# A change to a kernel

A Trainium2 kernel in raw Bass. Each change is traced through the code before it is run; then its result is given, and at the end why.

## The inputs

The reference program's inputs, by name, type and shape:

~~~text
x: float32 [16, 128, 128]
ctx_2048: float32 [16, 128, 256]
itok_Bx1_68_817: int32 [16, 1]
mask_BxS2_if0: int32 [16, 128]
mask_BxS2_fk1: float32 [16, 128]
g_xattn: float32 [4]
g_ffn: float32 [4]
L0_xattn_b: float32 [128]
L0_ffn_Wg: float32 [8, 128]
L0_ffn_bg: float32 [8]
L0_ffn_W1: float32 [8, 512, 128]
L0_ffn_b1: float32 [8, 512]
L0_ffn_W3: float32 [8, 512, 128]
L0_ffn_b3: float32 [8, 512]
L0_ffn_W2: float32 [8, 128, 512]
L0_ffn_b2: float32 [8, 128]
L1_xattn_W_in: float32 [128, 128]
L1_xattn_b_in: float32 [128]
L1_xattn_g_res: float32 [128]
L1_xattn_g_init: float32 [256]
L1_ffn_w1_w: float32 [512, 128]
L1_ffn_w1_s: float32 [512]
L1_ffn_w2_w: float32 [512, 128]
L1_ffn_w2_s: float32 [512]
L1_ffn_h1_w: float32 [512, 512]
L1_ffn_h1_s: float32 [512]
L1_ffn_h2_w: float32 [512, 512]
L1_ffn_h2_s: float32 [512]
L1_ffn_w3_w: float32 [128, 512]
L1_ffn_w3_s: float32 [128]
L2_xattn_W_src: float32 [256, 256]
L2_xattn_b_src: float32 [256]
L2_xattn_W_tgt: float32 [128, 128]
L2_xattn_b_tgt: float32 [128]
L2_xattn_W_out: float32 [128, 256]
L2_xattn_b_out: float32 [128]
L2_ffn_Wg: float32 [128, 8]
L2_ffn_bg: float32 [8]
L2_ffn_W1: float32 [8, 128, 512]
L2_ffn_b1: float32 [8, 512]
L2_ffn_W2: float32 [8, 512, 128]
L2_ffn_b2: float32 [8, 128]
L2_ffn_gamma: float32 [128]
L2_ffn_beta: float32 [128]
L3_xattn_w_qkv: float32 [384, 128]
L3_xattn_w_proj: float32 [128, 128]
L3_xattn_b_proj: float32 [128]
L3_ffn_router_w: float32 [128, 8]
L3_ffn_router_b: float32 [8]
L3_ffn_we_gate: float32 [8, 128, 128]
L3_ffn_we_up: float32 [8, 128, 128]
L3_ffn_we_down: float32 [8, 128, 128]
~~~

## The kernel

This version passes the check below. Parts that the changes do not touch are left out, as marked.

~~~python
from contextlib import ExitStack
import numpy as np
import concourse.bass as bass
from concourse import mybir
F32 = mybir.dt.float32
F32R = mybir.dt.float32r
I32 = mybir.dt.int32
U32 = mybir.dt.uint32
ALU = mybir.AluOpType
ACT = mybir.ActivationFunctionType
AX = mybir.AxisListType
NBAT = 16
# ... lines 13 to 23 left out
CP_COLS = [("ident", 128), ("tri", 128), ("dec", 128), ("iota", 128), ("ones", 128), ("iop", 1),
           ("kx", 1), ("qx", 1), ("before", 128), ("ecol", 128), ("first", 8), ("i128", 1), ("i32", 1)]
def places(cols):
    at, out = 0, {}
    for name, n in cols:
        out[name] = (at, at + n)
        at += n
    return out, at
WSP, WSN = places(WS_COLS)
VCP, VCN = places(VC_COLS)
BRP, BRN = places(BR_COLS)
CPP, CPN = places(CP_COLS)
# ... lines 36 to 69 left out
class Kernel:
    def __init__(self, nc, ctx, A, out):
# ... lines 72 to 76 left out
        self.SA, self.SB = (ctx.enter_context(nc.psum_tensor(f"banks{i}", [128, 1024], F32)) for i in range(2))
        self.PS = [t[:, 512 * i:512 * i + 512] for t in (self.SA, self.SB) for i in range(2)] + \
                  [ctx.enter_context(nc.psum_tensor(f"bank{i}", [128, 512], F32)) for i in range(4, 8)]
# ... lines 80 to 86 left out
        self.VC = sb(ctx, "VC", [128, VCN])
        self.BR = sb(ctx, "BR", [128, BRN])
        self.CP = sb(ctx, "CP", [128, CPN])
        self.RAW = sb(ctx, "RAW", [128, 2, RAWN])
        self.TG = sb(ctx, "TG", [128, 8])
        self.MK = sb(ctx, "MK", [128, NBAT])
        self.W = sb(ctx, "WGT", [128, 2, 16])
        self.PI = sb(ctx, "PI", [128, 2, 16], U32)
        self.Y = sb(ctx, "Y", [128, 3, 128])
        self.ST = sb(ctx, "ST", [128, 9, 32])
        self.RS = sb(ctx, "RS", [128, 9, 8])
        self.HALF = sb(ctx, "HALF", [128, 8])
        self.EXPB = sb(ctx, "EXPB", [128, 16])
        self.GB = sb(ctx, "GB", [128, 2, 128])
        self.ident = self.cp("ident")
        self.raw_in = [self.sig("raw0_loaded"), self.sig("raw1_loaded")]
        self.raw_freed = {}
    def sb(self, stack, name, shape, dt=F32):
        return stack.enter_context(self.nc.sbuf_tensor(name, shape, dt))
    def features(self, stack, tag):
        self.XTh, self.XTl = (self.sb(stack, f"XT{n}{tag}", [128, 2048], F32R) for n in "hl")
    def cp(self, n):
        return self.CP[:, CPP[n][0]:CPP[n][1]]
    def vc(self, n, i=0, k=1):
        a = VCP[n][0]
        return self.VC[:, a + i:a + i + k]
    def br(self, n):
        return self.BR[:, BRP[n][0]:BRP[n][1]]
    def ws(self, hi, n, a=0, b=None):
        s, e = WSP[n]
        return (self.WSh if hi else self.WSl)[:, s + a:(s + b if b is not None else e)]
    def wt(self, n, a=0, b=None):
        s, e = WSP[n]
        return self.WS[:, s + a:(s + b if b is not None else e)]
    def end_phase(self, counts):
        nc = self.nc
        self.phases += 1
        for e in (nc.tensor, nc.scalar, nc.vector, nc.gpsimd):
            e.drain().then_inc(self.phase_end.sem, 1)
        for e in (nc.tensor, nc.scalar, nc.vector, nc.gpsimd, nc.sync):
            e.wait_ge(self.phase_end.sem, 4 * self.phases)
        for name, n in counts.items():
            self.sig.done(name, n)
    def three(self, pe, out, ah, al, bh, bl, start=True, stop=True):
# ... lines 131 to 136 stand in the diff
        return i
    def sp_raw(self, i, src, n):
        sp = self.nc.sync
        if i >= 2:
            sp.wait_ge(*self.raw_freed[i - 2])
        sp.dma_start(self.RAW[:, i % 2, 0:n], src).then_inc(self.raw_in[i % 2].sem, 16)
    def raw(self, i):
        return self.RAW[:, i % 2, :]
    def raw_ready(self, i):
        return self.raw_in[i % 2](16 * (i // 2 + 1))
    def setup(self):
        nc, A, sig = self.nc, self.A, self.sig
        sp, act, dve, pool, pe = nc.sync, nc.scalar, nc.vector, nc.gpsimd, nc.tensor
        dv = self.dv
        self.SQ = SQ = self.sb(self.ctx, "SQ", [128, 4, NBAT])
        LI = self.sb(self.ctx, "LI", [128, NBAT], I32)
        CTX, X, BR, VC = self.CTX, self.X, self.BR, self.VC
        sp.dma_start(X[:, 0:4, :], A["x"][:, 0:4, :]).then_inc(sig("x0").sem, 16)
        sp.dma_start(self.CP[:, :], A["cpack"]).then_inc(sig("cp").sem, 16)
        act.dma_start(LI[:, :], A["lens"]).then_inc(sig("lens").sem, 16)
        act.dma_start(CTX[:, 0:4, :], A["ctx"][:, 0:4, :]).then_inc(sig("ctx0").sem, 16)
        act.dma_start(BR[:, :], A["brow"].to_broadcast([128, BRN])).then_inc(sig("br").sem, 16)
        pool.memset(self.HALF[:, :], -0.5)
        pool.memset(self.EXPB[:, :], float(np.exp(np.float64(1.0)))).then_inc(sig("consts").sem, 1)
        dve.wait_ge(*sig("lens")(16))
        dve.tensor_copy(SQ[:, 1, :], LI[:, :]).then_inc(sig("lens_f").sem, 1)
        pe.wait_ge(*sig("cp")(16))
        pe.wait_ge(*sig("lens_f")(1))
        pe.matmul(self.PS[7][:, 0:16], self.cp("tri"), SQ[:, 1, :], start=True, stop=True).then_inc(sig("ends").sem, 1)
    def dve_stats(self, slot, aps):
        dve, st = self.nc.vector, self.ST[:, slot, :]
        for i, ap in enumerate(aps):
            dve.bn_stats(st[:, 8 + 6 * i:14 + 6 * i], ap).then_inc(*self.dv.up())
        for i in range(len(aps)):
            dve.wait_ge(self.dv.sem, self.dv.n - len(aps) + 1 + i)
            ins = dve.bn_aggr(st[:, 2 * i:2 * i + 2], st[:, 8 + 6 * i:14 + 6 * i])
        ins.then_inc(self.sig("stats").sem, 1)
    def pool_rsqrt(self, n, slot, k, rms=False, over=1.0):
        pool, rs = self.nc.gpsimd, self.RS[:, slot, :]
        mul, add = (1.0 + LN_EPS, LN_EPS * LN_EPS) if rms else (over, over * LN_EPS)
        mv = self.ST[:, slot, 0:2 * k].rearrange("p (b c) -> p b c", c=2)
        pool.wait_ge(*self.sig("stats")(n))
        pool.tensor_scalar(rs[:, 0:k], mv[:, :, 1], mul, add, ALU.mult, ALU.add).then_inc(*self.po.up())
        pool.wait_ge(*self.po.now())
        pool.tensor_tensor(rs[:, 0:k], rs[:, 0:k], self.HALF[:, 0:k], ALU.pow).then_inc(self.sig("rsqrt").sem, 1)
    def dve_normal(self, n, slot, i, dst, src):
        dve = self.nc.vector
        dve.wait_ge(*self.sig("rsqrt")(n))
        return dve.tensor_scalar(dst, src, self.ST[:, slot, 2 * i:2 * i + 1], self.RS[:, slot, i:i + 1],
                                 ALU.subtract, ALU.mult)
    def pool_normal(self, n, slot, over, dst, src):
        pool, po, rs, mv = self.nc.gpsimd, self.po, self.RS[:, slot, :], self.ST[:, slot, 0:2]
        pool.wait_ge(*self.sig("stats")(n))
        pool.tensor_scalar(rs[:, 1:2], mv[:, 0:1], -1.0, 1.0, ALU.mult, ALU.mult).then_inc(*po.up())
        pool.tensor_scalar(rs[:, 0:1], mv[:, 1:2], over, over * LN_EPS, ALU.mult, ALU.add).then_inc(*po.up())
        pool.wait_ge(*po.now())
        pool.tensor_tensor(rs[:, 0:1], rs[:, 0:1], self.HALF[:, 0:1], ALU.pow).then_inc(*po.up())
# ... lines 194 to 199 stand in the diff
        self.NH = 128 // HD
        self.NG = self.NH // 4
        self.W = 128 * self.NG
        self.P = self.NH * NB // 8
        self.WO = 32 * self.NH
        sb = K.sb
        self.QT = sb(st, f"QT{tag}", [128, 4, self.W])
        self.NM = sb(st, f"NM{tag}", [128, 4, self.NH])
        self.NMT = sb(st, f"NMT{tag}", [self.NH, 2, 128])
        self.EE = sb(st, f"EE{tag}", [128, 2, 2 * self.P, 512])
        self.VV = sb(st, f"VV{tag}", [128, NV, self.WO])
        self.OT = sb(st, f"OT{tag}", [128, 2, self.WO + extra])
        self.ON = sb(st, f"ON{tag}", [128, 2, 160])
    def rows(self, ap):
        return ap.rearrange("p (h r) -> p h r", r=32)
    def constant_rows(self, eng, dst, n, col):
        one = self.K.cp("ones").unsqueeze(1).to_broadcast([128, n, 128])
        return eng.tensor_scalar(dst.rearrange("p (n k) -> p n k", k=128), one, col, 1.0, ALU.mult, ALU.mult)
    def init(self, eng, col):
        K = self.K
        eng.wait_ge(*K.sig("cp")(16))
        self.constant_rows(eng, self.QT[:, :, :].rearrange("p i w -> p (i w)"), 4 * self.NG, col).then_inc(K.sig("qc").sem, 1)
    def init_values(self):
        pool, K, HD, po = self.K.nc.gpsimd, self.K, self.HD, self.K.po
        pool.memset(self.VV[:, :, :], 0.0).then_inc(*po.up())
        pool.wait_ge(*po.now())
        v = self.VV[:, :, :].rearrange("p i (h r) -> p (i h) r", r=32)
        pool.memset(v[:, :, HD:HD + 1], 1.0).then_inc(K.sig("sums_made").sem, 1)
        pool.wait_ge(*K.sig("sums_made")(1))
    def act_values(self):
        act, K, HD, n = self.K.nc.scalar, self.K, self.HD, self.NV * self.WO // 128
        ones = K.cp("ones")
        act.activation(self.VV[:, :, :].rearrange("p i (n r) -> p (i n) r", r=128), ones.unsqueeze(1).to_broadcast([128, n, 128]),
                       ACT.Copy, scale=0.0).then_inc(*K.ac.up())
        act.wait_ge(*K.ac.now())
        v = self.VV[:, :, :].rearrange("p i (h r) -> p (i h) r", r=32)
        act.copy(v[:, :, HD:HD + 1], ones[:, 0:4 * n].unsqueeze(2)).then_inc(K.sig("sums_made").sem, 1)
    def counts(self):
        n, f = NBAT, NBAT * self.P
        return {"qc": 1, "sums_made": 1, "s1": f, "m1": f, "nm_turned": n, "nmt": n, "s2": f, "ee": f, "pv": n, "ot": n, "o_turned": n,
                "on": n, "part": self.parted} | {f"q{i}": 16 * 4 for i in range(4)} | {f"qm{i}": 16 * 4 for i in range(4)}
    parted = 0
    def fills(self, n):
        return self.P * n
    def places(self, p, i):
        if self.NB == 2:
            return [(2 * (p // 2) + i, 2 * (p % 2) + m // 2, m % 2) for m in range(4)]
        if self.NG == 2:
            return [(2 * (m // 2) + i, m % 2, 0) for m in range(4)]
        return [(2 * p + i, m, 0) for m in range(4)]
# ... lines 250 to 261 left out
    def sp_queries(self, b, src):
        return self.sp_rows(self.QT[0:128:self.step, b % 4, :], src, self.K.sig(f"q{b % 4}").sem)
    def sp_largest(self, b):
        sp, sig = self.K.nc.sync, self.K.sig
        sp.wait_ge(*sig("nmt")(b + 1))
        row = self.QT[31:128:32, b % 4, :]
        sp.dma_start(row.rearrange("u (g q) -> u g q", g=self.NG), self.NMT[:, b % 2, :]).then_inc(sig(f"qm{b % 4}").sem, 16)
    def queries_in(self, b):
        return self.K.sig(f"q{b % 4}")(16 * (b // 4 + 1))
    def largest_in(self, b):
        return self.K.sig(f"qm{b % 4}")(16 * (b // 4 + 1))
    def pool_values(self, slot, src, mult):
        pool = self.K.nc.gpsimd
        return pool.tensor_scalar(self.rows(self.VV[:, slot, :])[:, :, 0:self.HD],
                                  src.rearrange("p (h d) -> p h d", d=self.HD), mult, 1.0, ALU.mult, ALU.mult)
    def turn(self, T, src, n):
        pe = self.K.nc.tensor
        for g in range(n):
            ins = pe.transpose(T[:, 128 * g:128 * g + 128], src[:, 128 * g:128 * g + 128], self.K.ident)
        return ins
    def pe_largest(self, b, T):
        pe, sig = self.K.nc.tensor, self.K.sig
        pe.wait_ge(*sig("m1")(self.fills(b + 1)))
        return pe.transpose(T[0:self.NH, :], self.NM[:, b % 4, :], self.K.ident)
    def pe_scores(self, p, b1, moving, b3, keys):
        pe, sig, K = self.K.nc.tensor, self.K.sig, self.K
        do1, do3 = 0 <= b1 < NBAT, 0 <= b3 < NBAT
        n1, n3 = self.fills(b1) + p, self.fills(b3) + p
        if do1:
            if p == 0:
                pe.wait_ge(*self.queries_in(b1))
                self.pe_keys_in(b1)
            if n1 >= 1:
                pe.wait_ge(*sig("m1")(n1))
        if do3:
            if p == 0:
                pe.wait_ge(*self.largest_in(b3))
            if n3 >= 1:
                pe.wait_ge(*sig("ee")(n3))
        wide = 128 * self.NB
        for m in range(4):
            if self.NG == 2 and m == 2 and (do1 or do3):
                ins.then_inc(sig("part").sem, 1)
                self.parted += 1
                pe.wait_ge(*sig("part")(self.parted))
            if do1 and m % self.NB == 0:
                for i in range(2):
                    u, g, _ = self.places(p, i)[m]
                    r = slice(32 * u, 32 * u + 31)
                    out = K.SA[:, 512 * i + 128 * m:512 * i + 128 * m + wide]
                    if self.NB == 2:
                        out = out.rearrange("p (a k) -> p a k", a=2)
# ... lines 314 to 319 stand in the diff
                    u = (u + 2) % 4
                    r = slice(32 * u, 32 * u + 32)
                    ins = pe.matmul(K.SB[:, 512 * i + 128 * m:512 * i + 128 * m + 128], keys(kb, r, 128 * g),
                                    self.QT[r, b3 % 4, 128 * g:128 * g + 128], start=True, stop=True)
                if m == 3:
                    ins.then_inc(sig("s2").sem, 1)
    def pe_values(self, b, slots, h0, h1):
        pe, sig, NB = self.K.nc.tensor, self.K.sig, self.NB
        pe.wait_ge(*sig("ee")(self.fills(b + 1)))
        for g in range(h0 // 4, h1 // 4):
            for kb in range(NB):
                for u in range(4):
                    h = 4 * g + u
                    ins = pe.matmul(self.K.PS[4][32 * u:32 * u + 32, 128 * g:128 * g + 128],
                                    self.VV[:, slots[kb], 32 * h:32 * h + 32], self.weights(b, h, kb), start=(kb == 0),
                                    stop=(kb == NB - 1))
        return ins
    def pe_out(self, b, T):
        pe, sig = self.K.nc.tensor, self.K.sig
        pe.wait_ge(*sig("ot")(b + 1))
        self.turn(T, self.OT[:, b % 2, 0:self.WO], self.NH // 4).then_inc(sig("o_turned").sem, 1)
    def act_largest(self, b, T):
        act, sig = self.K.nc.scalar, self.K.sig
        act.wait_ge(*sig("nm_turned")(b + 1))
        if b >= 2:
            act.wait_ge(*self.largest_in(b - 2))
        return act.copy(self.NMT[:, b % 2, :], T[0:self.NH, :])
    def act_exp(self, b, p):
        act, sig = self.K.nc.scalar, self.K.sig
        if p == 0 and b >= 2:
            act.wait_ge(*sig("pv")(b - 1))
        act.wait_ge(*sig("s2")(self.fills(b) + p + 1))
        act.activation(self.EE[:, b % 2, 2 * p:2 * p + 2, :].rearrange("p i k -> p (i k)"), self.K.SB[:, :],
                       ACT.Exp).then_inc(sig("ee").sem, 1)
    def act_gather(self, b):
        act, sig = self.K.nc.scalar, self.K.sig
        act.wait_ge(*sig("pv")(b + 1))
        if b >= 2:
            act.wait_ge(*sig("o_turned")(b - 1))
        act.copy(self.OT[:, b % 2, 0:self.WO], self.K.PS[4][:, 0:self.WO]).then_inc(sig("ot").sem, 1)
    def dve_max(self, b, p):
        dve, sig, src = self.K.nc.vector, self.K.sig, self.K.SA[:, :]
        nm = self.NM[:, b % 4, :]
        if p == 0 and b >= 4:
            dve.wait_ge(*sig("nm_turned")(b - 3))
        if self.NB == 2:
            out = nm.rearrange("p (u g) -> p u g", u=4)[:, 2 * (p // 2):2 * (p // 2) + 2, 2 * (p % 2):2 * (p % 2) + 2]
            src = src.rearrange("p (i g k) -> p i g k", i=2, g=2)
        elif self.NG == 2:
            out = nm.rearrange("p (a i g) -> p i a g", a=2, i=2)
            src = src.rearrange("p (i a g k) -> p i a g k", i=2, a=2, g=2)
        else:
            out, src = nm[:, 8 * p:8 * p + 8], src.rearrange("p (m k) -> p m k", m=8)
        dve.wait_ge(*sig("s1")(self.fills(b) + p + 1))
        dve.tensor_reduce(out, src, AX.X, ALU.max, negate=True).then_inc(sig("m1").sem, 1)
    def dve_out(self, b, T):
        dve, sig, dv, NH, HD = self.K.nc.vector, self.K.sig, self.K.dv, self.NH, self.HD
        o3 = self.rows(T[:, 0:self.WO])
        on = self.ON[:, b % 2, :]
        rc = on[:, 128:128 + NH].unsqueeze(2)
        dve.wait_ge(*sig("o_turned")(b + 1))
        dve.reciprocal(rc, o3[:, :, HD:HD + 1]).then_inc(*dv.up())
        dve.wait_ge(*dv.now())
        dve.tensor_tensor(on[:, 0:128].rearrange("p (h d) -> p h d", d=HD), o3[:, :, 0:HD],
                          rc.to_broadcast([128, NH, HD]), ALU.mult).then_inc(sig("on").sem, 1)
    def pe_keys_in(self, b):
        raise NotImplementedError
class Heads0(Heads):
    def pe_keys_in(self, b):
        pe, sig = self.K.nc.tensor, self.K.sig
        pe.wait_ge(*sig(f"keys_in{b // 4}")(16))
        if b == 0:
            pe.wait_ge(*sig("key_masks")(16 * 4))
        if b % 4 == 0 and b >= 4:
            pe.wait_ge(*sig("key_masks")(16 * (b + 4)))
class Heads2(Heads):
    def pe_keys_in(self, b):
        pe, sig = self.K.nc.tensor, self.K.sig
        pe.wait_ge(*sig(f"keys_in{b % 4}")(16 * (b // 4 + 1)))
# ... lines 399 to 404 stand in the diff
        if b % 4 == 0:
            pe.wait_ge(*sig(f"context_in{b // 4}")(16))
class Attn0:
    LAST = NBAT + 3
    def __init__(self, K, st, early):
        self.K, self.early = K, early
        self.BMT = K.sb(st, "BMT0", [16, 2, 128])
        self.IT = K.sb(st, "IT0", [16, 1], I32)
        self.ITF = K.sb(st, "ITF0", [16, 1])
        self.B0 = K.sb(st, "B00", [16, 128])
        self.XN = K.sb(st, "XN0", [128, 2, 128])
        self.QC = K.sb(st, "QC0", [128, 2, 128])
        self.EQ, self.SC = (K.sb(st, n, [128, 512]) for n in ("EQ", "SC"))
        self.CB = self.UU = self.EQ
        self.MT = self.SC
        self.H = Heads0(K, st, "0", 8, 1, 4)
        self.KT = K.sb(st, "KT0", [128, 8, 512])
        self.keys_constant(K.nc.vector, 0)
    def keys_constant(self, eng, g):
        K = self.K
        if g < 2:
            eng.wait_ge(*K.sig("cp")(16))
        self.H.constant_rows(eng, self.KT[:, 4 * g:4 * g + 4, :].rearrange("p b k -> p (b k)"), 16, K.cp("kx")).then_inc(K.sig(f"kx{g}").sem, 1)
    def counts(self):
        n = NBAT
        return self.H.counts() | {"stats": n, "xn1": n, "x_turned": n, "qcc": n, "vv": n, "x_done": n,
                                  "key_masks": 16 * 16} | {f"kx{i}": 1 for i in range(2)} | \
            {"bm": 1, "itok": 16, "b0": 16} | {f"{n}{i}": 16 for n in ("x", "ctx") for i in range(1, 4)} | \
            {f"dep{n}": 4 for n in ("", "_eq", "_count", "_cb", "_sc", "_mix", "_mt", "_uu", "_sum", "_ms", "_rs")} | {f"keys_in{i}": 16 for i in range(4)}
    @staticmethod
    def stage(s):
        return (s - 1) // 3, (s - 1) % 3
    def sp_keys(self, g):
        K, sig, sp = self.K, self.K.sig, self.K.nc.sync
        if g < 2:
            sp.wait_ge(*sig(f"kx{g}")(1))
        else:
            sp.wait_ge(*sig("s2")(self.H.fills(4 * g - 4)))
        c = 4 * g % 8
        sp.dma_start(self.KT[0:128:4, c:c + 4, :], K.A["keys"][:, 4 * g:4 * g + 4, :]).then_inc(sig(f"keys_in{g}").sem, 16)
    def sp_masks(self, b0, b1):
        K, sig, sp = self.K, self.K.sig, self.K.nc.sync
        for u in range(4):
# ... lines 448 to 451 left out
        K, H, sig, sp = self.K, self.H, self.K.sig, self.K.nc.sync
# ... lines 453 to 488 left out
    def pe(self):
        K, H, sig, pe = self.K, self.H, self.K.sig, self.K.nc.tensor
        A, B, C = (K.PS[i][:, :] for i in (5, 6, 7))
        read_a, read_b, read_c = [], [], [sig("bidx")(1)]
        for s in range(0, self.LAST + 1):
            b1, b2, b3, b4 = s - 1, s - 2, s - 3, s - 4
            keys = lambda kb, r, c: self.KT[r, b3 % 8, c:c + 128]
            moving = lambda r, c: self.KT[r, b1 % 8, c:c + 128]
            H.pe_scores(0, b1, moving, b3, keys)
            if s < NBAT:
# ... lines 499 to 501 left out
                pe.transpose(A[:, 0:128], self.XN[:, s % 2, :], K.ident).then_inc(sig("x_turned").sem, 1)
# ... lines 503 to 513 left out
            H.pe_scores(1, b1, moving, b3, keys)
# ... lines 515 to 520 left out
            if 0 <= g < NGRP:
# ... lines 522 to 531 left out
                else:
                    pe.wait_ge(*sig("dep_mt")(g + 1))
                    pe.wait_ge(*sig("dep_uu")(g + 1))
                    for i in range(4):
                        c = slice(128 * i, 128 * i + 128)
# ... lines 537 to 541 left out
        K, H, sig, act = self.K, self.H, self.K.sig, self.K.nc.scalar
# ... lines 543 to 569 left out
        K, sig, dve, dv = self.K, self.K.sig, self.K.nc.vector, self.K.dv
# ... lines 571 to 579 left out
        K, H, sig, dve, dv = self.K, self.H, self.K.sig, self.K.nc.vector, self.K.dv
# ... lines 581 to 621 left out
        K, sig, dve, dv, SQ = self.K, self.K.sig, self.K.nc.vector, self.K.dv, self.K.SQ
# ... lines 623 to 629 left out
        K, sig, pool, po = self.K, self.K.sig, self.K.nc.gpsimd, self.K.po
# ... lines 631 to 646 left out
    def dve_depool_start(self, g):
        K, sig, dve, dv = self.K, self.K.sig, self.K.nc.vector, self.K.dv
        st, rs = K.ST[:, 4, :], K.RS[:, 4, :]
        cols = [(4 * g + i, slice(128 * i, 128 * i + 128)) for i in range(4)]
# ... lines 651 to 662 left out
        K, sig, dve, dv = self.K, self.K.sig, self.K.nc.vector, self.K.dv
# ... lines 664 to 677 left out
        K, sig, dve = self.K, self.K.sig, self.K.nc.vector
# ... lines 679 to 685 left out
    def dve_depool(self, g, part):
        K, sig, dve, dv = self.K, self.K.sig, self.K.nc.vector, self.K.dv
        rs = K.RS[:, 4, :]
        cols = [(4 * g + i, slice(128 * i, 128 * i + 128)) for i in range(4)]
# ... lines 690 to 709 left out
        K, sig, pool = self.K, self.K.sig, self.K.nc.gpsimd
# ... lines 711 to 716 left out
        K, H, sig, pool = self.K, self.H, self.K.sig, self.K.nc.gpsimd
# ... lines 718 to 740 left out
class Features:
    def __init__(self, K, XB, banks):
        self.K, self.XB, self.banks = K, XB, banks
    def dve_normal(self, g, n, slot):
        K = self.K
# ... lines 746 to 749 left out
        K, pe = self.K, self.K.nc.tensor
# ... lines 751 to 753 left out
        K, act = self.K, self.K.nc.scalar
        act.wait_ge(*K.sig("xn_turned")(n))
        act.copy(K.XTh[:, 512 * g:512 * g + 512], T).then_inc(K.sig("xt_hi").sem, 1)
    def dve_lo(self, n, g, T):
        K, dve, c = self.K, self.K.nc.vector, slice(512 * g, 512 * g + 512)
        dve.wait_ge(*K.sig("xt_hi")(n))
        dve.tensor_tensor(K.XTl[:, c], T, K.XTh[:, c].bitcast(F32), ALU.subtract).then_inc(K.sig("xt_lo").sem, 1)
class Early:
    def __init__(self, K, st, tag, raw0, src, WN, parts, behind, bank):
        self.K, self.raw0, self.src, self.WN, self.parts = K, raw0, src, WN, parts
# ... lines 764 to 766 left out
        self.T = K.PS[bank][:, :]
        self.stats_at = {4 * g + 3 + behind: g for g in range(3)}
        self.turn_at = {16: 0, 17: 1, 14 + behind: 2}
    def part(self, k):
        return slice(k * self.WN // self.parts, (k + 1) * self.WN // self.parts)
# ... lines 772 to 775 left out
        K, dve, dv, st = self.K, self.K.nc.vector, self.K.dv, self.K.ST[:, 5 + g, :]
# ... lines 777 to 783 left out
        K, pool, po = self.K, self.K.nc.gpsimd, self.K.po
# ... lines 785 to 793 left out
        K, act = self.K, self.K.nc.scalar
# ... lines 795 to 800 left out
        K, pe = self.K, self.K.nc.tensor
# ... lines 802 to 804 left out
        K, act = self.K, self.K.nc.scalar
        act.wait_ge(*K.sig("xn_turned")(g + 1))
        act.copy(K.XTh[:, 512 * g:512 * g + 512], T).then_inc(K.sig("xt_hi").sem, 1)
    def dve_lo(self, g, T):
        K, dve, c = self.K, self.K.nc.vector, slice(512 * g, 512 * g + 512)
# ... lines 810 to 823 left out
        K, dve = self.K, self.K.nc.vector
# ... lines 825 to 837 left out
        K, pool = self.K, self.K.nc.gpsimd
# ... lines 839 to 845 left out
class Router:
    TILES = 23
    def __init__(self, K, st, tag, raw0, wname, bname, gate, tgcol, behind, bank, chunks):
        self.K, self.tag, self.raw0, self.gate, self.tgcol, self.behind = K, tag, raw0, gate, tgcol, behind
        self.wname, self.bname, self.chunks = wname, bname, chunks
        self.T = K.PS[bank][:, :]
# ... lines 852 to 886 left out
    def act_hi(self, c):
        K, act = self.K, self.K.nc.scalar
        hi, _, src = self.chunk(c)
# ... lines 890 to 893 left out
        K = self.K
# ... lines 895 to 898 left out
        K, sp, sig = self.K, self.K.nc.sync, self.K.sig
# ... lines 900 to 906 left out
        K, sp, sig = self.K, self.K.nc.sync, self.K.sig
# ... lines 908 to 931 left out
        K, pe, sig = self.K, self.K.nc.tensor, self.K.sig
# ... lines 933 to 938 left out
        K, pe, sig = self.K, self.K.nc.tensor, self.K.sig
# ... lines 940 to 950 left out
        K, pe, sig = self.K, self.K.nc.tensor, self.K.sig
# ... lines 952 to 961 left out
        K, pe, sig, n = self.K, self.K.nc.tensor, self.K.sig, 2 * h + j + 1
# ... lines 963 to 973 left out
        K, pe, sig, T, sel = self.K, self.K.nc.tensor, self.K.sig, self.T, self.SEL[0:64, h, 0:self.TILES]
# ... lines 975 to 992 left out
        K, act, sig = self.K, self.K.nc.scalar, self.K.sig
# ... lines 994 to 1002 left out
        K, act, sig = self.K, self.K.nc.scalar, self.K.sig
# ... lines 1004 to 1013 left out
        K, sig, dve = self.K, self.K.sig, self.K.nc.vector
# ... lines 1015 to 1034 left out
    def dve_second(self, h):
        sig, dve, op, rm, b = self.K.sig, self.K.nc.vector, self.dve_small, self.RM, slice(8 * h, 8 * h + 8)
# ... lines 1037 to 1045 left out
                          ALU.add).then_inc(sig("sums").sem, 1)
    def dve_weights(self, h):
        K, sig, dve, op = self.K, self.K.sig, self.K.nc.vector, self.dve_small
        rm, b = self.RM, slice(8 * h, 8 * h + 8)
# ... lines 1050 to 1059 left out
    def dve_places(self, h):
        K, sig, dve, op = self.K, self.K.sig, self.K.nc.vector, self.dve_small
        b = slice(8 * h, 8 * h + 8)
# ... lines 1063 to 1077 left out
        K, sig, dve, n = self.K, self.K.sig, self.K.nc.vector, 2 * h + j
# ... lines 1079 to 1084 left out
            ins.then_inc(sig("columns").sem, 1)
    def dve_list(self, h, j):
        K, sig, dve, n = self.K, self.K.sig, self.K.nc.vector, 2 * h + j + 1
# ... lines 1088 to 1099 left out
        K, sig, dve, T, n = self.K, self.K.sig, self.K.nc.vector, self.T, self.TILES
# ... lines 1101 to 1106 left out
        K, dve, sig, dv = self.K, self.K.nc.vector, self.K.sig, self.K.dv
# ... lines 1108 to 1138 left out
        K, pool, sig = self.K, self.K.nc.gpsimd, self.K.sig
# ... lines 1140 to 1146 left out
        K, pool, po, sig = self.K, self.K.nc.gpsimd, self.K.po, self.K.sig
# ... lines 1148 to 1167 left out
        K, pool, sig = self.K, self.K.nc.gpsimd, self.K.sig
# ... lines 1169 to 1171 left out
        K, pool, sig, n = self.K, self.K.nc.gpsimd, self.K.sig, 2 * h + j
# ... lines 1173 to 1185 left out
        K = self.K
# ... lines 1187 to 1197 left out
        K = self.K
# ... lines 1199 to 1208 left out
class Experts:
    def __init__(self, K, st, early, tag, wname, bname, gate, chunks, NW, NC):
        self.K, self.early_part, self.tag, self.raw0, self.src, self.WN = K, early, tag, early.raw0, early.src, early.WN
# ... lines 1212 to 1239 left out
        K, sp, sig = self.K, self.K.nc.sync, self.K.sig
# ... lines 1241 to 1266 left out
        K = self.K
# ... lines 1268 to 1274 left out
        K, dve = self.K, self.K.nc.vector
# ... lines 1276 to 1280 left out
    def pe_logits(self, g, T):
        K, pe = self.K, self.K.nc.tensor
# ... lines 1283 to 1285 left out
        c = slice(512 * g, 512 * g + 512)
        K.three(pe, T[0:32, :], K.ws(1, self.wname), K.ws(0, self.wname), K.XTh[:, c], K.XTl[:, c]).then_inc(K.sig("logits").sem, 1)
    def act_logits(self, g, T):
        K, act = self.K, self.K.nc.scalar
# ... lines 1290 to 1292 left out
        K, pe = self.K, self.K.nc.tensor
# ... lines 1294 to 1298 left out
        K, sig, dve, dv = self.K, self.K.sig, self.K.nc.vector, self.K.dv
# ... lines 1300 to 1353 left out
        K, pool = self.K, self.K.nc.gpsimd
        pool.wait_ge(*K.sig("w_diff")(1))
        pool.tensor_tensor(self.RM[:, 4, :], K.EXPB[:, :], self.RM[:, 3, :], ALU.pow).then_inc(K.sig("w_pow").sem, 1)
    def pe_weights(self, T):
        K, pe = self.K, self.K.nc.tensor
        pe.wait_ge(*K.sig("cw")(1))
        pe.transpose(T[:, 0:128], self.O1[:, :], K.ident).then_inc(K.sig("c_turned").sem, 1)
    def act_weights(self, T):
        K, act = self.K, self.K.nc.scalar
# ... lines 1363 to 1371 left out
        K, sig, dve = self.K, self.K.sig, self.K.nc.vector
# ... lines 1373 to 1377 left out
class Routed:
    HALF = Router.TILES
    NT = 2 * Router.TILES
    def __init__(self, K, st, router, bank, target):
        self.K, self.R, tag = K, router, router.tag
        sb = K.sb
        router.T = K.PS[bank][:, :]
# ... lines 1385 to 1392 left out
        self.sums = Sums(K, self.BRAW[:, 0:1024].rearrange("p (b j d) -> p b j d", b=4, j=2), 0, 8, target)
        K.ys = self.ys = [K.nc.dram_tensor(f"ys{tag}{h}", (self.HALF * 128, 128), F32, kind="Internal").ap() for h in range(2)]
# ... lines 1395 to 1407 left out
        K, sp, sig, R = self.K, self.K.nc.sync, self.K.sig, self.R
# ... lines 1409 to 1431 left out
    def dve_positions(self, h):
        K, dve, sig, R, op = self.K, self.K.nc.vector, self.K.sig, self.R, self.R.dve_small
        tb, b = self.TB[:, h, :], slice(8 * h, 8 * h + 8)
# ... lines 1435 to 1442 left out
        K, dve, sig = self.K, self.K.nc.vector, self.K.sig
# ... lines 1444 to 1448 left out
        K, pool, sig = self.K, self.K.nc.gpsimd, self.K.sig
# ... lines 1450 to 1473 left out
        self.K.results = [self.stored(t) for t in range(self.NT - 3, self.NT)]
# ... lines 1475 to 1484 left out
    def pe_turn(self, t):
        K, pe, sig = self.K, self.K.nc.tensor, self.K.sig
# ... lines 1487 to 1489 left out
        pe.transpose(K.PS[7][:, 0:128], self.XG[:, t % 4, :], K.ident).then_inc(sig("xt_done").sem, 1)
    def act_hi(self, t):
        K, act, sig = self.K, self.K.nc.scalar, self.K.sig
# ... lines 1493 to 1497 left out
        K, dve, sig = self.K, self.K.nc.vector, self.K.sig
# ... lines 1499 to 1501 left out
        K, pe, sig = self.K, self.K.nc.tensor, self.K.sig
# ... lines 1503 to 1508 left out
    def pe_product(self, t, v, bank, a, n, bias):
        pe = self.K.nc.tensor
        xh, xl, one = self.XH[:, t % 2, :], self.XL[:, t % 2, :], self.ONE[:, t % 4, :]
        wh, wl = self.of(self.R.WH, v, a, a + n), self.of(self.R.WL, v, a, a + n)
        pe.matmul(bank, xh, wh, start=True, stop=False)
        pe.matmul(bank, xh, wl, start=False, stop=False)
        pe.matmul(bank, xl, wh, start=False, stop=False)
        return pe.matmul(bank, one, self.BI[:, bias:bias + n], start=False, stop=True)
    def pe(self):
        K, pe, sig = self.K, self.K.nc.tensor, self.K.sig
# ... lines 1519 to 1572 left out
        K, act, sig = self.K, self.K.nc.scalar, self.K.sig
# ... lines 1574 to 1635 left out
        K, dve, sig = self.K, self.K.nc.vector, self.K.sig
# ... lines 1637 to 1642 left out
class Routed0(Routed):
    NB = 1152
# ... lines 1645 to 1658 left out
        K = self.K
# ... lines 1660 to 1699 left out
        K, sig = self.K, self.K.sig
# ... lines 1701 to 1704 left out
    def second_weights(self, c):
        a = slice(512 * (c % 2), 512 * (c % 2) + 512)
# ... lines 1707 to 1709 left out
    def act_more(self, a, b):
        K, act, sig = self.K, self.K.nc.scalar, self.K.sig
        for c in range(a, b):
            hi, _, src = self.second_weights(c)
# ... lines 1714 to 1719 left out
        K, pool, sig = self.K, self.K.nc.gpsimd, self.K.sig
# ... lines 1721 to 1725 left out
        K, dve, sig = self.K, self.K.nc.vector, self.K.sig
# ... lines 1727 to 1731 left out
        K, pe, sig = self.K, self.K.nc.tensor, self.K.sig
# ... lines 1733 to 1739 left out
        K, act, sig = self.K, self.K.nc.scalar, self.K.sig
# ... lines 1741 to 1747 left out
        K, dve, sig = self.K, self.K.nc.vector, self.K.sig
# ... lines 1749 to 1754 left out
        K, pe, sig = self.K, self.K.nc.tensor, self.K.sig
# ... lines 1756 to 1778 left out
class Routed2(Routed):
    NB = 640
# ... lines 1781 to 1817 left out
    def pe_second(self, t, v):
# ... lines 1819 to 1823 left out
        for k in range(4):
            w = self.R.W2[:, bass.DynSlice(v, 1), k, :].rearrange("p o d -> p (o d)")
            c = slice(128 * k, 128 * k + 128)
# ... lines 1827 to 1830 left out
class Experts3(Experts):
# ... lines 1832 to 1871 left out
    def pe(self):
        K, sig, pe = self.K, self.K.sig, self.K.nc.tensor
        N = len(self.seq)
        for i in range(N + 3):
            if i < N:
                e, g, k = self.seq[i]
                c = slice(512 * g, 512 * g + 512)
# ... lines 1879 to 2002 left out
class Lead:
# ... lines 2004 to 2056 left out
    def pe_win(self):
        K, pe = self.K, self.K.nc.tensor
        pe.wait_ge(*K.sig("l_lo")(1))
        for i in range(4):
            c = slice(128 * i, 128 * i + 128)
# ... lines 2062 to 2072 left out
class Mlp:
# ... lines 2074 to 2110 left out
    def bank(self, u):
# ... lines 2112 to 2120 left out
    def pe_win(self, g):
# ... lines 2122 to 2125 left out
        for i in range(4):
            c = slice(512 * g + 128 * i, 512 * g + 128 * i + 128)
# ... lines 2128 to 2140 left out
    def pe_mlp(self, g):
        K, sig, pe = self.K, self.K.sig, self.K.nc.tensor
        c = slice(512 * g, 512 * g + 512)
# ... lines 2144 to 2147 left out
        for r in range(8):
# ... lines 2149 to 2152 left out
            K.three(pe, self.bank(u), *self.pe_w1(a, 128), xh, xl).then_inc(sig("m_h").sem, 1)
            if r == 1 and g >= 1:
                self.pe_last_turn(g - 1)
        for layer, base in ((0, 1024), (1, 3072)):
            order = [(o, i) for o in range(2) for i in range(3)] + [(0, 3), (1, 3)] + \
                    [(o, i) for o in range(2, 4) for i in range(4)]
            for q, (o, i) in enumerate(order):
# ... lines 2160 to 2164 left out
                ins = K.three(pe, self.bank(u), *self.pe_w1(base + 512 * i + 128 * o, 128), hh[:, i, 0, :], hh[:, i, 1, :],
# ... lines 2166 to 2191 left out
    def act(self):
        K, sig, act, F = self.K, self.K.sig, self.K.nc.scalar, self.F
        self.act_w1(0, 4)
        for g in range(NGRP):
            for a in range(13):
# ... lines 2197 to 2200 left out
                if a < 4:
                    act.wait_ge(*sig("m_h")(16 * g + 2 * a + 1))
                    ins = act.activation(s, self.bank(16 * g + 2 * a), ACT.Silu, scale=K.vc("w1s", a))
                elif a < 12:
                    o = (a - 4) % 4
                    act.wait_ge(*sig("m_h")(16 * g + 8 + a - 4 + 1))
                    ins = act.activation(s, self.bank(16 * g + 8 + a - 4), ACT.Gelu, scale=K.vc("h1s" if a < 8 else "h2s", o))
# ... lines 2208 to 2217 left out
    def dve_w1(self, n0, n1):
        K, sig, dve = self.K, self.K.sig, self.K.nc.vector
        for n in range(n0, n1):
            k, m = n // 2, 352 * (n % 2)
            w = slice(352 * n, 352 * n + 352)
# ... lines 2223 to 2245 left out
    def dve(self):
        K, sig, dve, F = self.K, self.K.sig, self.K.nc.vector, self.F
        self.dve_w1(0, 4)
        for g in range(NGRP):
            f = g + 1
            for k in range(4):
# ... lines 2252 to 2254 left out
                dve.scalar_tensor_tensor(out=self.P[:, n % 2, :], in0=self.bank(16 * g + 2 * k + 1), scalar=K.vc("w2s", k),
# ... lines 2256 to 2325 left out
class Attn2(Projected):
# ... lines 2327 to 2375 left out
    def pe(self):
# ... lines 2377 to 2382 left out
        for s in range(0, self.LAST + 1):
            b1, b3, b4, b5 = (s - i for i in (1, 3, 4, 5))
            keys = lambda kb, r, c: self.KT[r, b3 % NBAT, c:c + 128]
            moving = lambda r, c: self.KT[r, b1 % NBAT, c:c + 128]
# ... lines 2387 to 2395 left out
            H.pe_scores(0, b1, moving, b3, keys)
            if 0 <= b4:
                for r in read_o:
                    pe.wait_ge(*r)
                if 0 <= b5:
                    pe.wait_ge(*sig("on")(b5 + 1))
                    ins = pe.transpose(O[:, 256:384], H.ON[:, b5 % 2, 0:128], K.ident)
# ... lines 2403 to 2437 left out
    def pe_turns(self, s):
# ... lines 2439 to 2441 left out
        for i in range(2):
            pe.transpose(A[:, 128 * i:128 * i + 128], K.CTX[:, s, 128 * i:128 * i + 128], K.ident)
        pe.wait_ge(*sig("xn1")(s + 1))
        pe.transpose(A[:, 256:384], self.XN[:, s % 2, :], K.ident).then_inc(sig("x_turned").sem, 1)
    def act(self):
# ... lines 2447 to 2449 left out
        for s in range(0, self.LAST + 1):
            b1, b3, b4, b5 = (s - i for i in (1, 3, 4, 5))
            if 0 <= b4:
                c = slice(0 if b4 < NBAT else 256, 384 if 0 <= b5 else 256)
# ... lines 2454 to 2532 left out
class Attn3(Projected):
# ... lines 2534 to 2567 left out
        r = K.DEP[:, b, :]
        dve.wait_ge(*sig("e_rsqrt")(b + 1))
        dve.scalar_tensor_tensor(out=r, in0=r, scalar=K.ST[:, slot, 0:1], in1=K.GB[:, 0, :], op0=ALU.subtract,
                                 op1=ALU.mult).then_inc(*dv.up())
        dve.wait_ge(*dv.now())
        dve.scalar_tensor_tensor(out=K.X[:, b, :], in0=r, scalar=K.RS[:, slot, 0:1], in1=K.X[:, b, :], op0=ALU.mult,
                                 op1=ALU.add).then_inc(*dv.up())
        dve.wait_ge(*dv.now())
        K.dve_stats(b % 4, [K.X[:, b, :]])
    def keys_constant(self, eng, g):
        K = self.K
        self.H.constant_rows(eng, self.KT[:, 4 * g:4 * g + 4, :].rearrange("p b k -> p (b k)"), 16, K.cp("kx")).then_inc(K.sig(f"kx{g}").sem, 1)
    def sp_keys(self, g):
        K, sig, sp = self.K, self.K.sig, self.K.nc.sync
        sp.wait_ge(*sig(f"kx{g}")(1))
        sp.dma_start(self.KT[0:128:4, 4 * g:4 * g + 4, :], K.A["keys"][:, 4 * g:4 * g + 4, :]).then_inc(sig(f"context_in{g}").sem, 16)
    def counts(self):
        n = NBAT
        return self.H.counts() | self.sums.counts() | {"e_stats": n, "e_rsqrt": n, "scaled_q": 1, "stats": n, "vv": n, "vself": n, "xn1": n, "x_biased": n, "x_turned": n,
                                  "u_turned": n, "ft": n, "ut": n, "kq": n, "kqc": n, "proj": n, "outp": n,
                                  "x_done": n} | {f"keys_in{i}": 16 * 4 for i in range(4)} | {f"kx{i}": 1 for i in range(5)} | {f"context_in{i}": 16 for i in range(4)}
    def sp(self):
        K, H, sig, sp = self.K, self.H, self.K.sig, self.K.nc.sync
        self.sp_keys(0)
        for s in range(0, self.LAST + 1):
            b2 = s - 2
            if s == 4:
                self.early.sp()
            if 1 <= s < 4:
                self.sp_keys(s)
            if s < NBAT:
                sp.wait_ge(*sig("kqc")(s + 1))
                if s == 0:
                    sp.wait_ge(*sig("kx4")(1))
                if s >= 4:
                    sp.wait_ge(*sig("s2")(H.fills(s - 3)))
                elif s == 0:
                    sp.wait_ge(*sig("qc")(1))
                H.sp_rows(self.KT[0:128:4, NBAT + s % 4, :], self.KQ[:, s % 2, 128:256], sig(f"keys_in{s % 4}").sem)
                H.sp_queries(s, self.KQ[:, s % 2, 0:128])
            if 0 <= b2 < NBAT:
                H.sp_largest(b2)
    def pe(self):
# ... lines 2611 to 2616 stand in the diff
            moving = lambda r, c: self.KT[r, b1 % NBAT:own1 + 1:own1 - b1 % NBAT, c:c + 128]
            keys = lambda kb, r, c: self.KT[r, own3 if kb else b3 % NBAT, c:c + 128]
            slots = [b4 % 4, 4 + b4 % 4]
            def scores(j):
                H.pe_scores(j, b1, moving, b3, keys)
            def values(h):
                if 0 <= b4 < NBAT:
                    if h == 0:
                        pe.wait_ge(*sig("vv")(b4 + 1))
                        pe.wait_ge(*sig("vself")(b4 + 1))
                        if b4 >= 1:
                            pe.wait_ge(*sig("ot")(b4))
                    ins = H.pe_values(b4, slots, h, h + 4)
                    if h == 12:
                        ins.then_inc(sig("pv").sem, 1)
            if s < NBAT:
                for r in read_a:
                    pe.wait_ge(*r)
# ... lines 2635 to 2641 stand in the diff
            if 0 <= b2 < NBAT:
                H.pe_largest(b2, C[:, 0:128]).then_inc(sig("nm_turned").sem, 1)
                read_c.append(sig("nmt")(b2 + 1))
            if 0 <= b5:
                pe.wait_ge(*sig("on")(b5 + 1))
                pe.transpose(C[:, 128:256], H.ON[:, b5 % 2, 0:128], K.ident).then_inc(sig("u_turned").sem, 1)
                read_c.append(sig("ut")(b5 + 1))
# ... lines 2649 to 2654 stand in the diff
                for r in read_b:
                    pe.wait_ge(*r)
                for g in range(2):
                    ins = pe.matmul(B[:, 128 * g:128 * g + 128], K.wt("Wqkv", 128 * g, 128 * g + 128), f, start=True, stop=True)
                ins.then_inc(sig("kq").sem, 1)
# ... lines 2660 to 2665 stand in the diff
                read_a = [sig("vself")(s + 1)]
            if 0 <= b5:
                for r in read_c:
                    pe.wait_ge(*r)
                read_c = []
                pe.matmul(C[:, 256:384], self.UT[:, b5 % 2, :], K.wt("Wproj"), start=True, stop=True).then_inc(sig("outp").sem, 1)
                read_c.append(sig("x_done")(b5 + 1))
            self.early.pe(s, read_a)
            scores(3)
            if 0 <= b4 < NBAT:
                for r in read_b:
                    pe.wait_ge(*r)
                H.pe_out(b4, B)
                read_b = [sig("on")(b4 + 1)]
    def act(self):
        K, H, sig, act = self.K, self.H, self.K.sig, self.K.nc.scalar
        A, B, C = (K.PS[i][:, :] for i in (5, 6, 7))
        H.act_values()
        for s in range(0, self.LAST + 1):
            b2, b3, b4, b5 = (s - i for i in range(2, 6))
            def exps(*js):
                if 0 <= b3 < NBAT:
                    for j in js:
                        H.act_exp(b3, j)
            if s < NBAT:
                act.wait_ge(*sig("x_turned")(s + 1))
                if s >= 2:
                    act.wait_ge(*sig("proj")(s - 1))
                act.copy(self.FT[:, s % 2, :], A[:, 0:128]).then_inc(sig("ft").sem, 1)
            exps(0)
            if 0 <= b5:
                act.wait_ge(*sig("u_turned")(b5 + 1))
            if 0 <= b2 < NBAT:
                H.act_largest(b2, C[:, 0:128]).then_inc(sig("nmt").sem, 1)
            if 0 <= b5:
                if b5 >= 2:
                    act.wait_ge(*sig("outp")(b5 - 1))
                act.copy(self.UT[:, b5 % 2, :], C[:, 128:256]).then_inc(sig("ut").sem, 1)
            exps(1)
            if s < NBAT:
                act.wait_ge(*sig("kq")(s + 1))
                if s >= 2:
                    act.wait_ge(*sig(f"keys_in{(s - 2) % 4}")(16 * ((s - 2) // 4 + 1)))
# ... lines 2709 to 2715 left out
    def dve(self):
# ... lines 2717 to 2720 left out
        H.constant_rows(dve, H.QT[:, :, :].rearrange("p i w -> p (i w)"), 16, 0.0).then_inc(sig("qc").sem, 1)
# ... lines 2722 to 2835 left out
def constants():
# ... lines 2837 to 2843 left out
    cols = {"ident": np.eye(128, dtype=f), "tri": (i[:, None] <= i[None, :]).astype(f), "dec": dec,
# ... lines 2845 to 2851 left out
    cpack = np.concatenate([cols[n] for n, _ in CP_COLS], axis=1)
    return np.ascontiguousarray(cpack)
def kernel(**inputs):
# ... lines 2855 to 2861 left out
    def wide(w):
# ... lines 2863 to 2867 left out
    ws = {
        "Wg0": wide(a["L0_ffn_Wg"].T), "Wg2": wide(a["L2_ffn_Wg"]), "Wr3": wide(a["L3_ffn_router_w"]), "Win": a["L1_xattn_W_in"].T,
# ... lines 2870 to 2897 left out
    arrays = {
# ... lines 2899 to 2901 left out
        "wsmall": cat([ws[n] for n, _ in WS_COLS], axis=1), "vcols": cat([vcs[n] for n, _ in VC_COLS], axis=1),
        "brow": cat([brs[n] for n, _ in BR_COLS])[None, :],
# ... lines 2904 to 2921 left out
~~~

## The check

Each version is built for the chip and then run in the instruction-level simulator with its race detector on. The run must end, and the outputs must be finite and agree with the reference within bounds. A version can fail by a data race, a semaphore race, a deadlock, NaN or inf, wrong values, a read of memory that it has not written, or a refusal by the build. The simulator fills memory that was never written with NaN and refuses most reads of bytes that still belong to an earlier tile.

## Change 1, to the kernel above

~~~diff
--- before.py
+++ after.py
@@ -131,6 +131,9 @@
         pe.matmul(out, ah, bh, start=start, stop=False)
         pe.matmul(out, ah, bl, start=False, stop=False)
         return pe.matmul(out, al, bh, start=False, stop=stop)
+    def unused(self, bank, n):
+        for _ in range(n):
+            self.nc.tensor.transpose(self.PS[bank][:, 0:128], self.ident, self.ident)
     def turn4(self, pe, T, src):
         for G in range(4):
             i = pe.transpose(T[:, 128 * G:128 * G + 128], src[:, 128 * G:128 * G + 128], self.ident)
@@ -194,6 +197,7 @@
         pool.wait_ge(*po.now())
         return pool.tensor_scalar(dst, src, rs[:, 1:2], rs[:, 0:1], ALU.add, ALU.mult)
 class Heads:
+    beside = False
     def __init__(self, K, st, tag, HD, NB, NV, extra=0):
         self.K, self.HD, self.NB, self.NV = K, HD, NB, NV
         self.step = 32 // HD
@@ -314,6 +318,13 @@
                     ins = pe.matmul(out, self.QT[r, b1 % 4, 128 * g:128 * g + 128], moving(r, 128 * g), start=True, stop=True)
                 if m + self.NB == 4:
                     ins.then_inc(sig("s1").sem, 1)
+                if self.beside and not do3:
+                    for i in range(2):
+                        u, g, _ = self.places(p, i)[m]
+                        u = (u + 2) % 4
+                        r = slice(32 * u, 32 * u + 31)
+                        pe.matmul(K.SB[:, 512 * i + 128 * m:512 * i + 128 * m + wide].rearrange("p (a k) -> p a k", a=2),
+                                  self.QT[r, b1 % 4, 128 * g:128 * g + 128], moving(r, 128 * g), start=True, stop=True)
             if do3:
                 for i in range(2):
                     u, g, kb = self.places(p, i)[m]
@@ -399,6 +410,7 @@
         if b == 0:
             pe.wait_ge(*sig("key_masks")(16 * 4))
 class Heads3(Heads):
+    beside = True
     def pe_keys_in(self, b):
         pe, sig = self.K.nc.tensor, self.K.sig
         pe.wait_ge(*sig(f"keys_in{b % 4}")(16 * (b // 4 + 1)))
@@ -2611,6 +2623,8 @@
         K, H, sig, pe = self.K, self.H, self.K.sig, self.K.nc.tensor
         A, B, C = (K.PS[i][:, :] for i in (5, 6, 7))
         read_a, read_b, read_c = [], [sig("scaled_q")(1)], []
+        unused = lambda n: K.unused(4, n)
+        unused(80)
         for s in range(0, self.LAST + 1):
             b1, b2, b3, b4, b5 = (s - i for i in range(1, 6))
             own1, own3 = NBAT + b1 % 4, NBAT + b3 % 4
@@ -2635,7 +2649,11 @@
                 pe.wait_ge(*sig("xn1")(s + 1))
                 pe.transpose(A[:, 0:128], self.XN[:, s % 2, :], K.ident).then_inc(sig("x_turned").sem, 1)
                 read_a = [sig("ft")(s + 1)]
+            if s < 3:
+                unused(8)
             scores(0)
+            if 0 < s < 4:
+                unused(4)
             for r in read_c:
                 pe.wait_ge(*r)
             read_c = []
@@ -2649,6 +2667,8 @@
             values(0)
             values(4)
             scores(1)
+            if 0 < s < 3:
+                unused(4)
             if s < NBAT:
                 f = self.FT[:, s % 2, :]
                 pe.wait_ge(*sig("ft")(s + 1))
@@ -2660,6 +2680,8 @@
                 read_b = [sig("kqc")(s + 1)]
             values(8)
             scores(2)
+            if 0 < s < 4:
+                unused(4)
             values(12)
             if s < NBAT:
                 pe.matmul(A[:, 128:256], f, K.wt("Wqkv", 256, 384), start=True, stop=True).then_inc(sig("proj").sem, 1)
~~~

### Trace

1. The hunks, in order.
- `Kernel.unused(bank, n)`: n transposes of `ident` into `PS[bank][:, 0:128]`, with no semaphore.
- `Heads.beside = False`, and `Heads3.beside = True`.
- `pe_scores`: when `beside and not do3`, two more matmuls into `K.SB` (banks 2 and 3) per even `m`, reading `QT` and the moving keys on rows of `(u + 2) % 4`.
- `Attn3.pe`: `unused(80)` at the start, `unused(8)` before `scores(0)` for s < 3, and `unused(4)` after `scores(0)`, `scores(1)` and `scores(2)` in early stages. All go to bank 4.

2. Sizes. `slots` has two entries and `values(12)` covers heads 12 to 15, so NB = 2 and NH = 16. Then NG = 4, P = 16*2/8 = 4, `wide` = 256, and `fills(b)` = 4b. With NG = 4 the `part` branch is not taken, so it does not matter that the new block leaves `ins` untouched.

3. When do the extra matmuls run? `do1` needs 0 <= s-1 < 16 and `not do3` needs s-3 < 0 or s-3 >= 16.
- s=1: b1=0, b3=-2, extras run.
- s=2: b1=1, b3=-1, extras run.
- s=3: b3=0, none.
- s=16: b1=15, b3=13, none. s=17 has no `do1`.

So they run in two stages, 4 values of p, m = 0 and 2, i = 0 and 1: 32 matmuls in all.

4. Shapes. The output `K.SB[:, 512*i+128*m : +256]` viewed as `p a k` is [128, 2, 128]. For m=2, i=1 the columns are 768:1024, inside 1024 and inside bank 3. The stationary operand is `QT[32u:32u+31, b1%4, 128g:+128]`, 31 rows by 128. `moving(r, 128*g)` steps `KT` from b1 to 16+b1%4, giving [31, 2, 128]. For p=0, u = 0 and 1 become 2 and 3, rows 64:95 and 96:127. For p=2, u = 2 and 3 become 0 and 1. These starts are the same four the original matmuls use. TensorE writes fp32 PSUM from SBUF, which is legal.

5. Are the shifted rows written before p=0 reads them? `queries_in(b1)` waits for 16 on `q0`, and the query DMA fills `QT[0:128:step]` over all partitions. Other rows were set by `constant_rows(dve, H.QT..., 0.0)`, and SP waits `qc` before the first query DMA. Own keys go to `KT[0:128:4, 16 + s%4]` on all row groups after `kx4`; context slots come after `kx0` through `context_in0`. PE waits both in `pe_keys_in` at p=0. All four row groups are therefore ready. The extra slice stops at row 32u+30, so row 31, which `sp_largest` writes for a batch, is not touched.

6. Does a later writer overtake these reads? `QT` slot 0 and own-key slot 16 are rewritten at s=4, after SP waits `s2(H.fills(1))` = 4. That increment sits on a bank-3 matmul of s=3, later in PE order than every extra. The Trainium skill's TensorE page states that matmuls start and complete in program order, so the extras have finished by then. Slot 1 follows at s=5 with `s2` >= 8. This closes.

7. Readers of SB. The printed reader is `act_exp`, which waits `s2(fills(b)+p+1)`, first value 1. That comes after s=3 p=0 has written m = 0..3 in both banks, 512 columns each, with `start=True`. The extras' results are overwritten before any read, and ACT is not in SB during s=1 and s=2. From s=3 on no extra is issued, so none meets an ACT read. The printed `Attn3` code takes `PS[5]`, `PS[6]` and `PS[7]` besides.

8. Row tiles in one bank. Bank 2 gets row tile 2 from p=0 and p=1, then row tile 0 from p=2 and p=3. The PSUM page in the Trainium skill warns that TensorE writes from different row tiles into one bank must not coincide. Is p=1 to p=2 ordered? `m1(n1)` covers the SA matmul carrying `s1`, but the m=2 extras are issued after it, so the semaphore does not cover them directly. Between them at s=1 stand `unused(4)` and two `Wqkv` matmuls, each contracting over all 128 rows, plus the waits on `ft` and `read_b`. A full-height matmul uses every row group, so the row-tile-2 stream has passed before row tile 0 starts. PE must also wait out a DVE reduction of 1024 columns in `m1`, while at most two short extras remain.

9. The other changes of tile. s=1 p=3 (tile 0) to s=2 p=0 (tile 2): the XN transpose and `unused(8)` intervene, all full height. s=2 p=3 (tile 0) to s=3 p=0, whose SB matmul uses u=2: `unused(8)` is gone at s=3, but `pe.transpose(A[:, 0:128], self.XN...)` still runs since 3 < 16, and `largest_in(0)` and `m1(8)` are waited on. p=0 to p=1 and p=2 to p=3 keep the tile. The bare residue is that no semaphore names the extras themselves; a detector demanding one would object.

10. Bank 4. `unused` writes columns 0:128 at the start and for s = 0..3. `values` first writes bank 4 at s=4, on the same engine, with `start=True` at kb=0, and all contract over full height. ACT reads it in `act_gather` only after `pv(1)`. After s=3 no `unused` is issued, so no transpose meets that read. Cleared bits do no harm, as each value group starts afresh.

11. Earlier users of banks 2 to 4. `end_phase` drains four engines and makes all of them wait for 4*phases, and the first SA write has no guard of its own either. The call before `Attn3` is not printed. `ident` has been loaded since setup.

12. Semaphores. No new increment or wait exists, so `counts()` keeps its totals, and the extras lengthen PE without a cycle.

13. Weighing. Operands are written, results are dead, and reuse is guarded. The riskiest access is the bank-2/3 extra when the row tile changes, closed by the full-height matmuls and the `m1` wait between. A pass is forecast, with a row-tile bank conflict as the main remaining doubt.

Verdict before the run: it passes the check (chance of passing: 79 in 100).

### Result

The version failed with a data race.

~~~text
PsumBankConflict: PSUM bank conflict (core 0): PE WRITE(banks1) and the earlier PE WRITE(banks1) both use PSUM bank 2, partitions 0-31, and nothing orders them: the earlier instruction is PE instruction #4077 and engine PE is only synchronized with PE instructions through #4076. PSUM collision: two Tensor Engine matmuls from different row tiles (stationary operands at SBUF partitions 64 and 0, tiling mode 32x128) write the same PSUM bank quadrant (partitions 0-127 and 0-127) without ordering. The PE array runs different row tiles of one tiling mode concurrently; on trn2 this is NRT error 1004 (PSUM_COLLISION) at 4 or more fp32 columns per matmul and silently wrong sums at 1-2 columns.
Prior Instruction I-17000 :  PE Matmult out=[dt.float32@banks1_set+256:[[1024, 128], [1, 256]]] in=[dt.float32@KT6_set+655744:[[10240, 31], [8192, 2], [1, 128]], dt.float32@QT6_set+131456:[[2048, 31], [1, 128]]] start_tensor_calc=True stop_tensor_calc=True tile_size=(32, 128) tile_position=(64, 0) 
Current Instruction I-17013 :  PE Matmult out=[dt.float32@banks1_set:[[1024, 128], [1, 256]]] in=[dt.float32@KT6_set:[[10240, 31], [8192, 2], [1, 128]], dt.float32@QT6_set:[[2048, 31], [1, 128]]] start_tensor_calc=True stop_tensor_calc=True tile_size=(32, 128) tile_position=(0, 0) 
~~~

## Trying a fix

Steps 8 and 9 already found this. The prior write is bank 2's `m=2` extra of p=1, row tile 64, #4077; `m1` covers only #4076, the matmul carrying `s1`. The current write is p=2's first extra, row tile 0. In this check the full-height matmuls between them supply no synchronization.

~~~diff
--- before.py
+++ after.py
@@ -317,6 +317,4 @@
                         out = out.rearrange("p (a k) -> p a k", a=2)
                     ins = pe.matmul(out, self.QT[r, b1 % 4, 128 * g:128 * g + 128], moving(r, 128 * g), start=True, stop=True)
-                if m + self.NB == 4:
-                    ins.then_inc(sig("s1").sem, 1)
                 if self.beside and not do3:
                     for i in range(2):
@@ -324,6 +322,8 @@
                         u = (u + 2) % 4
                         r = slice(32 * u, 32 * u + 31)
-                        pe.matmul(K.SB[:, 512 * i + 128 * m:512 * i + 128 * m + wide].rearrange("p (a k) -> p a k", a=2),
-                                  self.QT[r, b1 % 4, 128 * g:128 * g + 128], moving(r, 128 * g), start=True, stop=True)
+                        ins = pe.matmul(K.SB[:, 512 * i + 128 * m:512 * i + 128 * m + wide].rearrange("p (a k) -> p a k", a=2),
+                                        self.QT[r, b1 % 4, 128 * g:128 * g + 128], moving(r, 128 * g), start=True, stop=True)
+                if m + self.NB == 4:
+                    ins.then_inc(sig("s1").sem, 1)
             if do3:
                 for i in range(2):
~~~

With extras present, `s1` now rides on the last one, so the next fill's `m1` wait covers every extra before the row tile changes: p=1 to p=2, s=1 to s=2, and s=2 to s=3. Without extras `ins` is still the SA matmul. One increment per fill remains, so `counts()` holds, and DVE still starts after the SA writes. No cycle arises, since the extras wait on nothing. What remains is a bank 4 fault in unprinted code. Chance of passing: 90 in 100.

The patched version passed the check.

The run confirms that moving `s1` onto the last extra removes the conflict; the patched version was not run on a chip. It cures the fault and keeps all the extras. It gives up the overlap of the two `m=2` extras of a fill with that fill's DVE reduction, at s=1 and s=2. The bank 4 fault that the try named as what remains did not appear in the run. Both hunks were tested only together. No other printed place needs the same mend.

## Why change 1 failed

The deciding rule stands in the message and in the Trainium skill's PSUM page: different row tiles of one tiling mode must not write one bank quadrant unordered. Before the change, `s1` and `m1` ordered the SA fills, and `s2` and `ee` the SB fills, with `s1` and `s2` each raised by its fill's last matmul. The chip outcome is unclear: that page leaves this synchronization to software, while the `m1` wait includes a 1024-column DVE reduction, likely a wide time margin.

The trace in hindsight. Step 8 visited the exact pair and found that "the semaphore does not cover them directly". It then closed the question with "A full-height matmul uses every row group, so the row-tile-2 stream has passed before row tile 0 starts" and with the length of the DVE reduction. The first is a rule of order that no material shown supports. The second is a timing margin, not an order.

The printed order already showed the uncovered matmuls: `ins.then_inc(sig("s1").sem, 1)`, then the extra block, with `pe.wait_ge(*sig("m1")(n1))` as the guard of the next fill.

Step 9 closed the tile changes from s=1 to s=2 and from s=2 to s=3 by similar reasoning. The wait `m1(4)`, which it did not name, and the wait `m1(8)`, which it did, missed the last extras in the same way, so those changes were likely exposed too (not run separately); in the patched version the same waits cover them. Its remark that "a detector demanding one would object" was the right finding, but step 13 called the access "closed by the full-height matmuls and the `m1` wait between" and kept the conflict only as the main remaining doubt.

To carry over. When matmuls from changing row tiles of one tiling mode write one bank quadrant of PSUM, check that before the row tile changes PE has an explicit drain, or a wait that rests on an increment by the last matmul of the old row tile or by a matmul or transpose issued after it. Intervening full-height matmuls and elapsed time do not count as that order in this check.
